# A change to a kernel

A Trainium2 kernel in raw Bass. Each change is traced through the code before it is run; then its result is given, and at the end why.

## The inputs

From the reference program:

~~~python
kernel_name = 'mk_conv_attn_hybrid_d4_conv_nchw1024_r4_160d8e'
~~~

The reference program's inputs, by name, type and shape:

~~~text
x: float32 [16, 256, 14, 14]
L0_conv_w1: float32 [64, 256, 1, 1]
L0_conv_b1: float32 [64]
L0_conv_g1: float32 [64]
L0_conv_be1: float32 [64]
L0_conv_w2: float32 [64, 64, 3, 3]
L0_conv_b2: float32 [64]
L0_conv_g2: float32 [64]
L0_conv_be2: float32 [64]
L0_conv_w3: float32 [256, 64, 1, 1]
L0_conv_b3: float32 [256]
L0_conv_g3: float32 [256]
L0_conv_be3: float32 [256]
L0_conv_residual_scale: float32 [1]
L1_conv_Wf: float32 [64, 256]
L1_conv_bf: float32 [64]
L1_conv_gf: float32 [64]
L1_conv_btf: float32 [64]
L1_conv_mf: float32 [64]
L1_conv_vf: float32 [64]
L1_conv_Wg: float32 [64, 256]
L1_conv_bg: float32 [64]
L1_conv_gg: float32 [64]
L1_conv_btg: float32 [64]
L1_conv_mg: float32 [64]
L1_conv_vg: float32 [64]
L1_conv_Wh: float32 [64, 256]
L1_conv_bh: float32 [64]
L1_conv_Wv: float32 [256, 64]
L1_conv_bv: float32 [256]
L2_attn_w_attn: float32 [256, 768]
L2_attn_b_attn: float32 [768]
L2_attn_w_proj: float32 [256, 256]
L2_attn_b_proj: float32 [256]
L2_ffn_norm_w: float32 [256]
L2_ffn_wq: float32 [256, 512]
L2_ffn_keys: float32 [8, 64, 2, 32]
L2_ffn_expert_down: float32 [4096, 256]
L2_ffn_expert_up: float32 [4096, 256]
L3_attn_Wq: float32 [256, 128]
L3_attn_Wk: float32 [256, 128]
L3_attn_Wv: float32 [256, 128]
L3_attn_Wout: float32 [128, 256]
L3_attn_bout: float32 [256]
L3_ffn_router_w: float32 [256, 8]
L3_ffn_w1: float32 [8, 256, 1024]
L3_ffn_b1: float32 [8, 1024]
L3_ffn_w2: float32 [8, 1024, 256]
L3_ffn_b2: float32 [8, 256]
~~~

## The kernel

This version passes the check below. Parts that the changes do not touch are left out, as marked.

~~~python
import concourse.bass as bass
from concourse import mybir
from contextlib import ExitStack
F32 = mybir.dt.float32
BF16 = mybir.dt.bfloat16
U32 = mybir.dt.uint32
ALU = mybir.AluOpType
ACT = mybir.ActivationFunctionType
LN_EXP = "natural_log_exp_and_others"
AX_X = mybir.AxisListType.X
LN_EPS, RMS_EPS = 1e-5, 1e-5
P = 128
B, C, HI, WI = 16, 256, 14, 14
HW = HI * WI
NT = B * HW
KC = C // P
TH = HW // 2
def wait(eng, semaphore, value):
    if isinstance(value, int) and value <= 0:
        return
    eng.wait_ge(semaphore, value)
# ... lines 22 to 26 left out
class Chain:
    def __init__(self, eng, semaphore):
        self.eng, self.sem = eng, semaphore
        self.base, self.k, self.start, self.per = 0, 0, 0, None
    def turn(self, n, units=1):
        if isinstance(n, int) and n == 0:
            self.start, self.k = self.k, 0
            self.base = self.start
        else:
            if self.per is None:
                self.per = self.k
            assert self.k == self.per and self.per % units == 0
            self.base, self.k = self.start + n * (self.per // units), 0
    def step(self, ins):
        ins.then_inc(self.sem, 1)
        self.k += 1
    def wait(self, but=0):
        self.eng.wait_ge(self.sem, self.base + self.k - but)
# ... lines 45 to 55 left out
    def sb(self, name, shape, dt=F32):
        return self.ctx.enter_context(self.nc.sbuf_tensor(f"{self.name}_{name}", shape, dt))
    def ps(self, name, shape=(P, 512), dt=F32):
        return self.ctx.enter_context(self.nc.psum_tensor(f"{self.name}_{name}_ps", list(shape), dt))
    def sem(self, name):
        s = self.nc.alloc_semaphore(f"{self.name}_{name}")
        self.sems.append(s)
        return s
# ... lines 64 to 67 left out
def constants(nc, S):
    ident = S.sb("ident", [P, P])
# ... lines 70 to 196 left out
def l0_conv(nc, x_dram, w, x, ident):
# ... lines 198 to 210 left out
    with Scope(nc, "l0") as S:
# ... lines 212 to 250 left out
        LOW, HIGH = slice(0, MID), slice(MID, P)
# ... lines 252 to 345 left out
        def _(act):
# ... lines 347 to 356 left out
            for j, c in enumerate(ORDER):
                dst = padded_rows(c)[LOW, :, 1:1 + HI, 1:1 + WI]
                nc.scalar.activation(dst, cps[c][LOW, 0:N].rearrange("p (b h w) -> p b h w", b=IPC, h=HI),
                                     ACT.Relu, scale=scale[LOW, 0:1], bias=shift[LOW, 0:1]).then_inc(padded_low, 1)
# ... lines 361 to 367 left out
            for c in range(NPAIR):
                nc.scalar.activation(y2[:, c, :].rearrange("p (r w) -> p r w", w=WI),
                                     cps[c][:, 0:IPC * NW].rearrange("p (r w) -> p r w", w=RW)[:, :, 0:WI],
                                     ACT.Relu, scale=scale[:, 1:2], bias=shift[:, 1:2]).then_inc(act2_done, 1)
            for i in range(HELD):
                act.wait_ge(conv3_done, i + 1)
                nc.scalar.activation(y3[:, i, :], bank3(i)[:, 0:N], ACT.Copy).then_inc(y3_out, 1)
            rstd_of(2, slice(2, 4), 4)
            for i, (c, k, h) in enumerate(TILES):
                act.wait_ge(sum_done, i + 1)
                nc.scalar.activation(x_tile(i), y3[:, i, :], ACT.Relu, bias=shift3[:, k:k + 1]).then_inc(res_done, 1)
            act.wait_ge(res_done, len(TILES))
        @block.vector
        def _(dve):
# ... lines 382 to 387 left out
            nc.vector.tensor_copy(w1t[:, :, :].rearrange("p k (d m) -> p k d m", d=2),
                                  cps[7][:, 0:KC * MID].rearrange("p (k m) -> p k m", k=KC).unsqueeze(2).broadcast_to([P, KC, 2, MID])).then_inc(w1_ready, 1)
# ... lines 390 to 415 left out
            affine(0, slice(0, 1), gam1, bet1).then_inc(aff_ready, 1)
# ... lines 417 to 433 left out
            nc.vector.tensor_tensor(mv[:, 1, 1:2], mv[:, 1, 1:2], dev[:, :], ALU.add).then_inc(var_ready, 1)
            centre(slice(1, 2), bias2, mv[:, 1:2, 0])
            affine(1, slice(1, 2), gam2, bet2).then_inc(aff_ready, 1)
# ... lines 437 to 452 left out
            nc.vector.tensor_scalar(shift3[:, :], shift[:, 2:4], rsc[:, 4:5], None, ALU.mult).then_inc(aff_ready, 1)
            dve.wait_ge(aff_ready, 3)
            for i, (c, k, h) in enumerate(TILES):
                src = y3[:, i, :] if i < HELD else bank3(i)[:, 0:N]
                nc.vector.scalar_tensor_tensor(y3[:, i, :], src, scale3[:, k:k + 1], x_tile(i), ALU.mult, ALU.add).then_inc(sum_done, 1)
def l1_attention(nc, x, expert_in, out_rows, w, ident):
# ... lines 459 to 461 left out
    with Scope(nc, "l1") as S:
# ... lines 463 to 487 left out
        w_in, consts, w_turned, w_ready = S.sem("w_in"), S.sem("consts"), S.sem("w_turned"), S.sem("w_ready")
# ... lines 489 to 508 left out
        def _(sp):
# ... lines 510 to 517 left out
            def body(n, p):
                wait(sp, h_done, n - 1)
                sp.dma_start(xi[p][:, :, :], image(x, n)).then_inc(xi_in[p], 16)
                for rows, width, top in ((expert_in, C + 2, 0), (out_rows, C, 1)):
                    sp.dma_start(rows[bass.ds(top + n * HW, HW), :].rearrange("(t q) d -> q t d", q=TH),
                                 blank[:, 0:width].unsqueeze(1).broadcast_to([TH, 2, width])).then_inc(blanked, 16)
# ... lines 524 to 531 left out
        def _(pe):
# ... lines 533 to 539 left out
            pe.wait_ge(w_ready, 1)
# ... lines 541 to 561 left out
            def turn(n, p):
                pe.wait_ge(pn_ready, n + 1)
                wait(pe, pt_ready, n - 1)
                for t in range(2):
                    for u in range(2):
                        mm = nc.tensor.transpose(pt_ps[p][0:TH, u * HW + t * TH:u * HW + (t + 1) * TH], pn[p][:, t, u * TH:(u + 1) * TH],
                                                 ident[0:TH, 0:TH])
                mm.then_inc(t_done, 1)
# ... lines 570 to 592 left out
        def _(act):
# ... lines 594 to 607 left out
            def mixed_out(n, p):
                act.wait_ge(h_done, n - p + 2)
                wait(act, z_done, n - 1)
                nc.scalar.activation(ht[p][:, :, :], h_ps[0:TH, 2 * p * MID:(2 * p + 2) * MID].rearrange("q (t m) -> q t m", t=2),
                                     ACT.Copy).then_inc(h_ready, 1)
# ... lines 613 to 615 left out
            def both(i, last):
# ... lines 617 to 627 left out
                for p in range(2):
# ... lines 629 to 631 left out
                    nc.scalar.activation(pt[p][:, :, :], pt_ps[p][0:TH, 0:2 * HW].rearrange("p (u t) -> p u t", u=2), ACT.Copy).then_inc(pt_ready, 1)
# ... lines 633 to 642 left out
        def _(dve):
            dve.wait_ge(w_turned, 1)
            nc.vector.tensor_copy(wt[:, :, :, :], a_ps[0][:, 0:KC * 3 * MID].rearrange("p (k j m) -> p k j m", k=KC, j=3))
            nc.vector.tensor_copy(wvt[:, :], a_ps[1][0:MID, 0:C]).then_inc(w_ready, 1)
            dve.wait_ge(w_in, 16 * N_W)
            dve.wait_ge(rstd_ready, 1)
            nc.vector.tensor_tensor(scale[:, :], col[:, :, 1], rstd[:, :], ALU.mult).then_inc(link_s, 1)
            nc.vector.tensor_tensor(tmp[:, :], col[:, :, 0], col[:, :, 3], ALU.subtract).then_inc(link_s, 1)
            dve.wait_ge(link_s, 2)
            nc.vector.tensor_tensor(tmp[:, :], tmp[:, :], scale[:, :], ALU.mult).then_inc(link_s, 1)
            dve.wait_ge(link_s, 3)
            nc.vector.tensor_tensor(shift[:, :], tmp[:, :], col[:, :, 2], ALU.add).then_inc(aff_ready, 1)
            def both(i):
                for p in range(2):
# ... lines 657 to 660 left out
                    nc.vector.tensor_scalar(nm[p][:, :], inv[p][:, :], -SCALE, None, ALU.mult).then_inc(max_done, 1)
# ... lines 662 to 678 left out
def attention(nc, name, x, mean_w, ident, heads, causal, q_scale, out_scale, load_w, w_out, b_qkv, b_out):
# ... lines 680 to 712 left out
    with Scope(nc, name) as S:
# ... lines 714 to 747 left out
        w_ready, b_done, b_ready = S.sem("w_ready"), S.sem("b_done"), S.sem("b_ready")
# ... lines 749 to 772 left out
        def _(sp):
# ... lines 774 to 792 left out
            for n in range(-LEAD_A, B):
# ... lines 794 to 800 left out
                if a < B:
# ... lines 802 to 808 left out
                    for s, (dst, loads) in enumerate(((stq[a % NB], q_loads), (stk[a % NB], k_loads))):
                        sp.wait_ge(dumped[p][s], 16 * (a // 2 + 1))
                        for g0, g1, j0, j1 in loads:
# ... lines 812 to 814 left out
                            sp.dma_start(dst[g0 * D:g1 * D, :, :].rearrange("r h t -> r (h t)"), src).then_inc(stacked[a % NB], 16)
# ... lines 816 to 818 left out
        def _(pool):
            def add_halves(i):
                wait(pool, mean_done, i - 1)
                xi = image(x, i)
                nc.gpsimd.tensor_tensor(xs[i % 2][:, :], xi[:, 0, :], xi[:, 1, :], ALU.add).then_inc(summed, 1)
            def add_squares(i):
                pool.wait_ge(squared, i + 1)
                wait(pool, var_done, i)
                nc.gpsimd.tensor_tensor(ss[:, :], sq[:, 0, :], sq[:, 1, :], ALU.add).then_inc(sq_summed, 1)
# ... lines 828 to 832 left out
            def constants_in():
                nc.gpsimd.tensor_copy(ident_b[:, :], ident[0:TH, 0:TH]).then_inc(consts, 1)
# ... lines 835 to 863 left out
        def _(pe):
# ... lines 865 to 894 left out
            def turn_max(n):
# ... lines 896 to 898 left out
                nc.tensor.transpose(io_ps[1][0:2 * heads, 0:TH], mx[n % 2][:, :, :].rearrange("p h t -> p (h t)"),
                                    ident[0:TH, 0:TH]).then_inc(m_turned, 1)
# ... lines 901 to 957 left out
            for n in range(-LEAD_N, B + 1):
                i_n, a, s = n + LEAD_N, n + LEAD_A, n + LEAD_S
                if n == -LEAD_A:
                    pe.wait_ge(w_in, 16 * n_w)
                    pe.wait_ge(w_ready, 2)
# ... lines 963 to 973 left out
                if n == 0:
                    pe.wait_ge(filled, 2 * NB)
                    if b_qkv is not None:
                        pe.wait_ge(b_ready, 1)
# ... lines 978 to 1004 left out
        def _(act):
# ... lines 1006 to 1016 left out
            def projected(a, s):
# ... lines 1018 to 1020 left out
                if b_qkv is None:
                    nc.scalar.activation(full[s][:, :], io_ps[s][:, 0:MT * HW], ACT.Copy, scale=scale).then_inc(full_ready[s], 1)
# ... lines 1023 to 1055 left out
            ins.then_inc(w_ready, 1)
# ... lines 1057 to 1082 left out
        def _(dve):
            chain = Chain(dve, own)
            def centre(i):
                dve.wait_ge(mean_done, i + 1)
                wait(dve, v_done, i - 1)
                nc.vector.tensor_tensor(xn[i % 2][:, :, :], image(x, i), ln_ps[:, 0:HW].unsqueeze(1).broadcast_to([P, KC, HW]),
                                        ALU.subtract).then_inc(centred, 1)
            def scale(i):
                dve.wait_ge(rstd_ready, i + 1)
                nc.vector.tensor_tensor(xn[i % 2][:, :, :], xn[i % 2][:, :, :], rstd[:, :].unsqueeze(1).broadcast_to([P, KC, HW]),
                                        ALU.mult).then_inc(normed, 1)
# ... lines 1094 to 1100 left out
            def cut_rest(a, s):
# ... lines 1102 to 1104 left out
                nc.vector.tensor_tensor(pieces[s][:, 2, :], rest[s][:, :], pieces[s][:, 1, :], ALU.subtract).then_inc(cut[s], 1)
            def cut_max(n):
# ... lines 1107 to 1112 left out
                nc.vector.scalar_tensor_tensor(mrow[n % 2][:, 1, :], top, -1.0, mrow[n % 2][:, 0, :], ALU.mult, ALU.subtract).then_inc(m_cut, 1)
# ... lines 1114 to 1121 left out
            def normalize(n, b):
# ... lines 1123 to 1125 left out
                nc.vector.scalar_tensor_tensor(o[n % 2][:, b, :], o_ps[:, 0:HW], out_scale, rinv[e % 2][:, :], ALU.mult, ALU.mult).then_inc(o_ready, 1)
            def add_out(n):
                dve.wait_ge(proj_done, n + 1)
                for k in range(KC):
                    ins = nc.vector.scalar_tensor_tensor(image(x, n)[:, k, :], io_ps[1][:, k * HW:(k + 1) * HW], bo[:, k:k + 1],
                                                         image(x, n)[:, k, :], ALU.add, ALU.add)
                ins.then_inc(x_done, 1)
# ... lines 1133 to 1137 left out
            ins.then_inc(w_ready, 1)
            for n in range(-LEAD_N, B + 1):
                i_n, a, s = n + LEAD_N, n + LEAD_A, n + LEAD_S
                if n == -1:
                    dve.wait_ge(c_in, 16 * n_c)
                    if b_qkv is not None:
                        dve.wait_ge(b_done, 1)
                        nc.vector.scalar_tensor_tensor(bo[:, :], o_ps[:, 0:KC], out_scale, bo[:, :], ALU.mult, ALU.add).then_inc(b_ready, 1)
                        dve.wait_ge(b_ready, 1)
# ... lines 1147 to 1186 left out
def peer_ffn(nc, x, xn_dram, mean_w, w, ident):
    NH, NK, DK, TOP = 8, 64, 32, 16
    G16 = 2 * NH
    NP = NH * TOP
    TT = 128
    NTILE = 2
    CT = NTILE * TT
    NCHUNK = NT // CT
    HH, PP = NTILE * NH, NTILE * NP
    J = 32
    HT = TT // 2
    NHB = 2 * NTILE
    GT = HT // 4
    R = 4
# ... lines 1201 to 1205 left out
    with Scope(nc, "peer") as S:
# ... lines 1207 to 1209 left out
        oh_a = [S.sb(f"oh_a{p}", [P, HT, P], BF16) for p in range(2)]
        oh_h = [S.sb(f"oh_h{p}", [P, HT, J], BF16) for p in range(2)]
        oh_l = [S.sb(f"oh_l{p}", [P, HT, J], BF16) for p in range(2)]
# ... lines 1213 to 1220 left out
        v16, i16 = S.sb("v16", [TT, NTILE * G16, TOP]), S.sb("i16", [TT, NTILE * G16, TOP], U32)
        cv = sc[0]
        starts_b, ranks_b = S.sb("starts_b", [TT, TOP, TOP], BF16), S.sb("ranks_b", [TT, TOP, TOP], BF16)
        flat = [oh_a[p][0:TT, :, :].rearrange("t r k -> t (r k)") for p in range(2)]
        sel = [flat[p][:, 0:TOP * PP].rearrange("t (a k) -> t a k", a=TOP) for p in range(2)]
        def behind(p, word, words, dt):
            o = TOP * PP + 2 * word
            return flat[p][:, o:o + 2 * words].bitcast(dt)
        t1, t2, t3 = (behind(0, i * PP, PP, F32) for i in range(3))
        bits, col = behind(0, 3 * PP, PP, U32), behind(0, 4 * PP, PP, U32)
        pos_b, col_b = behind(0, 5 * PP, PP // 2, BF16), behind(0, 5 * PP + PP // 2, PP // 2, BF16)
        f16 = behind(0, 6 * PP, PP, F32).rearrange("t (h a) -> t h a", a=TOP)
        p16 = behind(0, 7 * PP, PP, U32).rearrange("t (h a) -> t h a", a=TOP)
# ... lines 1234 to 1240 stand in the diff
        sim_ps = [S.ps(f"sim{p}") for p in range(2)]
        tr_ps, out_ps = S.ps("tr"), S.ps("out")
        w_in, d_in, w_turned = S.sem("w_in"), S.sem("d_in"), S.sem("w_turned")
# ... lines 1244 to 1257 stand in the diff
        xn = up[:, :, :].rearrange("p j d -> p (j d)")[:, 0:KC * NT].rearrange("p (k t) -> p k t", k=KC)
        room = dt[:, :, :, :].rearrange("p k j e -> p (k j e)")
        def spot(o, n=1):
            return room[:, o * N:(o + n) * N]
        sq = [spot(2 * p, 2).rearrange("p (k t) -> p k t", k=KC) for p in range(2)]
        xs, ss, lnv, rs = ([spot(4 + 2 * i + p) for p in range(2)] for i in range(4))
        eps_col, nw = room[:, 12 * N:12 * N + 1], room[:, 12 * N + 1:12 * N + 1 + KC]
        mean_ps, var_ps = x_ps[0:2], x_ps[2:4]
        summed, mean_ready, centred, squared = S.sem("summed"), S.sem("mean_ready"), S.sem("centred"), S.sem("squared")
        sq_summed, var_ready, ln_ready, rs_ready = S.sem("sq_summed"), S.sem("var_ready"), S.sem("ln_ready"), S.sem("rs_ready")
        normed, stored, nw_loaded, eps_set = S.sem("normed"), S.sem("stored"), S.sem("nw_loaded"), S.sem("eps_set")
# ... lines 1269 to 1275 stand in the diff
            return dram.rearrange("(i h j) d -> h i j d", h=2, j=J)[h]
        def chunks(eng, chunk):
            for p in range(2):
                chunk(p, p, CT, CT)
            with eng.Fori(1, NCHUNK // 2 - 1) as i:
                for p in range(2):
                    chunk(2 * i + p, p, CT, CT)
            for p in range(2):
                chunk(NCHUNK - 2 + p, p, CT, CT if p == 0 else REST)
            chunk(NCHUNK, 0, REST, 0)
        def tile_rows(tokens):
            return [min(TT, tokens - t0) for t0 in range(0, tokens, TT)]
        @block.sync
        def _(sp):
# ... lines 1290 to 1306 left out
            for p in range(2):
                sp.dma_start(xc[p][:, :, :], xn_dram[:, :, p * CT:(p + 1) * CT].rearrange("k p t -> p k t")).then_inc(xc_in[p], 16)
# ... lines 1309 to 1315 left out
            def body(i):
                for p in range(2):
                    n = 2 * i + p
                    sp.wait_ge(h_done, NPAIR * (n + 1))
                    sp.dma_start(xc[p][:, :, :], xn_dram[:, :, bass.ds((n + 2) * CT, CT)].rearrange("k p t -> p k t")).then_inc(xc_in[p], 16)
            steps(sp, NCHUNK // 2 - 1, body)
            sp.wait_ge(h_done, NPAIR * (NCHUNK - 1))
            sp.dma_start(xc[0][:, :, 0:REST], xn_dram[:, :, NCHUNK * CT:NT].rearrange("k p t -> p k t")).then_inc(xc_in[0], 16)
        @block.gpsimd
        def _(pool):
# ... lines 1326 to 1332 left out
            def candidates(n, t):
                pool.wait_ge(halves_done, NTILE * n + t + 1)
# ... lines 1335 to 1337 left out
                for a0, na, nb in CAND:
# ... lines 1339 to 1344 left out
                    else:
                        out = out.rearrange("t h (a b) -> t h a b", a=na)
                        v1 = v1.unsqueeze(3).broadcast_to([TT, NH, na, nb])
                        v2 = v2.unsqueeze(2).broadcast_to([TT, NH, na, nb])
                    nc.gpsimd.tensor_tensor(out, v1, v2, ALU.add).then_inc(cand_ready, 1)
                    o += na * nb
            def index_steps(n):
                nc.gpsimd.tensor_copy(i16f, i16[:, :, :]).then_inc(i16_copied, 1)
                pool.wait_ge(i16_copied, n + 1)
                for half in range(2):
                    entries = i16f.rearrange("t (h w) a -> t w a h", w=2)[:, half, :, :]
                    nc.gpsimd.tensor_tensor(step16[:, half, 1:TOP, :], entries[:, 1:TOP, :], entries[:, 0:TOP - 1, :],
                                            ALU.subtract).then_inc(steps_ready, 1)
                    nc.gpsimd.tensor_copy(step16[:, half, 0, :], entries[:, 0, :]).then_inc(steps_ready, 1)
            def weigh(n, jp, cols):
# ... lines 1360 to 1368 stand in the diff
                for jp in range(NPAIR):
                    weigh(n, jp, now)
                    if jp in tables:
# ... lines 1372 to 1377 stand in the diff
            def mean(n):
                pe.wait_ge(summed, n + 1)
                wait(pe, centred, n - 1)
                nc.tensor.matmul(mean_ps[n % 2][:, 0:N], mean_w[:, :], xs[n % 2], start=True, stop=True).then_inc(mean_ready, 1)
            def variance(n):
# ... lines 1383 to 1385 left out
            def queries(n, p, cols):
                if isinstance(n, int) and n == 0:
                    pe.wait_ge(normed, 1)
                    source = xn
                else:
# ... lines 1391 to 1396 stand in the diff
                                              source[:, k, 0:cols], start=(k == 0), stop=(k == KC - 1))
                mm.then_inc(q_done, 1)
            def scores(n, t, rows):
                pe.wait_ge(q_ready, n + 1)
                if t > 0:
                    pe.wait_ge(sim_ready, NTILE * n + t)
                for m in range(4):
                    mm = nc.tensor.matmul(sim_ps[m // 2][0:rows, (m % 2) * 4 * NK:(m % 2 + 1) * 4 * NK], qt[:, m, t * TT:t * TT + rows],
                                          keys_b[:, m, :], start=True, stop=True)
                mm.then_inc(sim_done, 1)
            def hidden(n, p, cols):
                for jp in range(NPAIR):
                    b = jp % 4
                    if jp < 4:
                        pe.wait_ge(m_copied, 4 * NHB * n + 4 * (cols // HT) - 3 + jp)
                    else:
                        pe.wait_ge(gelu_done, NPAIR * n + jp - 3)
                    for jj in range(2):
                        for k in range(KC):
# ... lines 1416 to 1428 stand in the diff
                    if hb == 0:
                        wait(pe, gelu_done, NPAIR * n - 3 + q)
                    else:
                        pe.wait_ge(m_copied, 4 * NHB * n + 4 * (hb - 1) + q + 1)
                    for i in range(GT):
                        t = q * GT + i
                        nc.tensor.matmul(x_ps[q][:, i * J:(i + 1) * J], oh_a[hb % 2][:, t, :], oh_h[hb % 2][:, t, :], start=True, stop=False)
                        mm = nc.tensor.matmul(x_ps[q][:, i * J:(i + 1) * J], oh_a[hb % 2][:, t, :], oh_l[hb % 2][:, t, :], start=False, stop=True)
                    mm.then_inc(m_done, 1)
            def experts_out(n, cols, next_rows):
                wait(pe, x_done, n)
                for m in range(KC):
                    for j in range(J):
                        if m == 0 and j % 2 == 0:
# ... lines 1443 to 1452 stand in the diff
            mm.then_inc(w_turned, 1)
            for n in range(2):
                mean(n)
            for n in range(NLN):
                variance(n)
                if n + 2 < NLN:
                    mean(n + 2)
                if n == 1:
                    queries(0, 0, CT)
                if n == 3:
                    pe.wait_ge(keys_ready, 1)
                    scores(0, 0, TT)
# ... lines 1465 to 1468 left out
            for s in range(J // JS):
                pe.wait_ge(d_in, 32 * (s + 1))
                for r in range(4):
# ... lines 1472 to 1474 left out
                    for jj in range(2):
                        for k in range(KC):
                            j = 2 * r + jj
                            mm = nc.tensor.transpose(x_ps[i % 4][:, (2 * jj + k) * P:(2 * jj + k + 1) * P],
                                                     stage[s % 2][:, j * C + k * P:j * C + (k + 1) * P], ident[:, :])
# ... lines 1480 to 1487 stand in the diff
                    scatter(n, hb)
                    if hb == 0 and then > 0:
                        queries(n + 1, 1 - p, then)
                    if 0 < hb <= len(next_rows):
                        scores(n + 1, hb - 1, next_rows[hb - 1])
                hidden(n, p, now)
                experts_out(n, now, next_rows)
            chunks(pe, chunk)
        @block.scalar
        def _(act):
# ... lines 1498 to 1514 left out
            def score_out(n, t, rows):
                act.wait_ge(sim_done, NTILE * n + t + 1)
                for b in range(2):
                    ins = nc.scalar.activation(sc[t][0:rows, 8 * b:8 * b + 8, :], sim_ps[b][0:rows, :].rearrange("p (g k) -> p g k", g=8), ACT.Copy)
                ins.then_inc(sim_ready, 1)
# ... lines 1520 to 1532 left out
            for i in range(16):
                act.wait_ge(w_turned, i + 2)
                nc.scalar.activation(dt[:, :, 2 * i:2 * i + 2, :].rearrange("p k j e -> p j k e"),
                                     x_ps[i % 4][:, :].rearrange("p (j k e) -> p j k e", j=2, k=KC), ACT.Copy).then_inc(w_out, 1)
            def scattered(n, hb):
                for q in range(4):
                    act.wait_ge(m_done, 4 * NHB * n + 4 * hb + q + 1)
                    ts = slice(hb * HT + q * GT, hb * HT + (q + 1) * GT)
                    nc.scalar.activation(g[:, :, ts], x_ps[q][:, 0:GT * J].rearrange("p (t j) -> p j t", j=J), ACT.Copy).then_inc(m_copied, 1)
            def hidden_out(n, cols):
                for jp in range(NPAIR):
                    act.wait_ge(h_done, NPAIR * n + jp + 1)
# ... lines 1545 to 1560 stand in the diff
                for hb in range(now // HT):
                    scattered(n, hb)
                    if hb == 0 and then > 0:
                        wait(act, g_done, NPAIR * n)
                        query_out(n + 1, then)
# ... lines 1566 to 1573 stand in the diff
            def add_halves(n):
                wait(dve, mean_ready, n - 1)
                xt = tok(x, n)
                nc.vector.tensor_tensor(xs[n % 2], xt[:, 0, :], xt[:, 1, :], ALU.add).then_inc(summed, 1)
            def centre(n):
                dve.wait_ge(mean_ready, n + 1)
                nc.vector.tensor_tensor(tok(xn, n), tok(x, n), mean_ps[n % 2][:, 0:N].unsqueeze(1).broadcast_to([P, KC, N]),
                                        ALU.subtract).then_inc(centred, 1)
            def add_squares(n):
                dve.wait_ge(squared, n + 1)
                wait(dve, var_ready, n - 1)
                nc.vector.tensor_tensor(ss[n % 2], sq[n % 2][:, 0, :], sq[n % 2][:, 1, :], ALU.add).then_inc(sq_summed, 1)
# ... lines 1586 to 1661 left out
            def top_halves(n, t, rows):
                dve.wait_ge(sim_ready, NTILE * n + t + 1)
                nc.vector.memset(pad[:, 1 + t:2 + t], 0.0)
                groups = slice(t * G16, (t + 1) * G16)
                top16(v16[0:rows, groups, :], i16[0:rows, groups, :], [sc[t][0:rows, q, :] for q in range(G16)])
                chain.wait()
                nc.vector.memset(pad[:, 3 + t:4 + t], 0.0).then_inc(halves_done, 1)
            def make_codes(n, tiles):
                rows = tiles[0]
                chain.wait()
                wait(dve, m_done, 4 * NHB * n)
                for t in range(len(tiles)):
                    dve.wait_ge(cand_ready, len(CAND) * (NTILE * n + t + 1))
# ... lines 1675 to 1687 stand in the diff
                chain.step(nc.vector.tensor_scalar(t2, pos_b, 40.0, -4.0, ALU.is_ge, ALU.mult))
                chain.step(nc.vector.tensor_scalar(t3, pos_b, 56.0, -3.0, ALU.is_ge, ALU.mult))
                reached(0, pos_b, starts_b)
                chain.wait(but=1)
                chain.step(nc.vector.tensor_tensor(t1, t1, t2, ALU.add))
# ... lines 1693 to 1696 left out
                chain.step(nc.vector.scalar_tensor_tensor(bits, t1, 15.0, t3, ALU.add, ALU.add))
# ... lines 1698 to 1710 left out
                fold(0, 1, i1)
                chain.wait(but=1)
                times_steps(1)
                for size in (H, H // 2, H // 4, 1):
                    chain.wait()
                    fold(1, size, i2)
                chain.wait()
# ... lines 1718 to 1747 stand in the diff
                nc.vector.tensor_tensor(xs, xs, out_ps[:, 0:KC * CT].rearrange("p (k t) -> p k t", k=KC)[:, :, 0:cols], ALU.add).then_inc(x_done, 1)
            for t in range(NTILE):
                top_halves(0, t, TT)
            make_codes(0, tile_rows(CT))
            def chunk(n, p, now, then):
# ... lines 1753 to 1766 stand in the diff
                    make_codes(n + 1, tile_rows(then))
            chunks(dve, chunk)
            add_out(NCHUNK, REST)
def moe_ffn(nc, x, expert_in, out_rows, y_dram, mean_w, w, ident):
    E, F = 8, 1024
# ... lines 1772 to 1782 left out
    with Scope(nc, "moe") as S:
# ... lines 1784 to 1788 left out
        rows = S.sb("rows", [P, NTILES, CW])
# ... lines 1790 to 1795 left out
        before = [S.sb(f"before{p}", [P, PAD + NTILES, E]) for p in range(2)]
# ... lines 1797 to 1810 left out
        bank = [S.ps(f"b{q}") for q in range(8)]
# ... lines 1812 to 1820 left out
        scored, turned, own, var_ready = S.sem("scored"), S.sem("turned"), S.sem("own"), S.sem("var_ready")
# ... lines 1822 to 1901 left out
        def _(pe):
# ... lines 1903 to 1907 left out
            nc.tensor.transpose(bank[5][:, E * KF:E * KF + E * KC], b2_rows[:, :], ident[0:E * KC, 0:E * KC]).then_inc(b1_turned, 1)
            for g in range(NG):
# ... lines 1910 to 1914 left out
                for j in group(g):
# ... lines 1916 to 1918 left out
                    mm.then_inc(turned, 1)
# ... lines 1920 to 1986 left out
        def _(act):
# ... lines 1988 to 1990 left out
            nc.scalar.activation(b2[:, :], bank[5][:, E * KF:E * KF + E * KC], ACT.Copy).then_inc(b1_ready, 1)
# ... lines 1992 to 2010 left out
            def experts(i, last):
                for p in range(2):
                    e = 2 * i + p
                    wait(act, y_done, KC * (e - 1))
                    for f in range(KF):
                        act.wait_ge(h_done, KF * e + f + 1)
                        nc.scalar.activation(h[p][:, f, :], a_ps[f % 4][:, 0:CAP], ACT.Relu, bias=b1[:, bass.ds(e * KF + f, 1)]).then_inc(h_ready, 1)
# ... lines 2018 to 2025 left out
        def _(dve):
# ... lines 2027 to 2033 left out
            nc.vector.tensor_tensor(centred[:, :, :], router[:, :, :], col_mean[:, :].unsqueeze(1).broadcast_to([P, KC, E]),
                                    ALU.subtract).then_inc(router_ready, 1)
# ... lines 2036 to 2038 left out
            def spread(g):
                js = group(g)
                for j in js:
                    dve.wait_ge(turned, min(j // 2 * 2 + 2, NTILES))
                    chain.step(nc.vector.bn_stats(stats[:, j, :], row_ps(j)))
                chain.wait()
                for j in js:
                    ins = nc.vector.bn_aggr(mv[:, j, :], stats[:, j:j + 1, :])
                ins.then_inc(var_ready, 1)
            def shifts(g):
# ... lines 2049 to 2051 left out
                nc.vector.scalar_tensor_tensor(shift[:, a:b], mv[:, a:b, 0], -1.0, rs[:, a:b], ALU.mult, ALU.mult).then_inc(shift_ready, 1)
# ... lines 2053 to 2060 left out
            nc.vector.tensor_tensor(dist[:, :, :], logits, each(best), ALU.subtract).then_inc(dist_ready, 1)
# ... lines 2062 to 2077 left out
            nc.vector.tensor_tensor(dist[:, :, :], dist[:, :, :], each(rs), ALU.mult).then_inc(dist_ready, 1)
# ... lines 2079 to 2108 left out
            def slots_out(e, p):
                for s in range(4):
                    dve.wait_ge(y_turned, 2 * e + s // 2 + 1)
                    nc.vector.tensor_scalar(y[p][:, s, :], t_ps[s // 2][0:ST, (s % 2) * C:(s % 2 + 1) * C], gates[p][:, s:s + 1], None,
                                            ALU.mult).then_inc(y_ready, 1)
            def experts(i):
                for p in range(2):
# ... lines 2116 to 2118 left out
                    nc.vector.scalar_tensor_tensor(token_f[:, :], ein[p][:, :, C], 0.0, vacant[:, bass.ds(e, 1), :].rearrange("p o s -> p (o s)"),
                                                   ALU.is_equal, ALU.mult).then_inc(token_step, 1)
                    dve.wait_ge(token_step, 2 * e + 1)
                    nc.vector.tensor_tensor(token_f[:, :], token_f[:, :], ein[p][:, :, C], ALU.add).then_inc(token_step, 1)
# ... lines 2123 to 2128 left out
                    for k in range(KC):
                        dve.wait_ge(y_done, KC * e + k + 1)
                        wait(dve, y_turned, 2 * e)
                        nc.vector.tensor_scalar(yt[:, k, :], y_ps[k][:, 0:CAP], b2[:, bass.ds(e * KC + k, 1)], None, ALU.add).then_inc(yt_ready, 1)
# ... lines 2133 to 2140 left out
def network(nc, w, y_dram):
    with Scope(nc, "net") as S:
        ident, mean_w = constants(nc, S)
# ... lines 2144 to 2174 left out
~~~

## The check

Each version is built for the chip and then run in the instruction-level simulator with its race detector on. The run must end, and the outputs must be finite and agree with the reference within bounds. A version can fail by a data race, a semaphore race, a deadlock, NaN or inf, wrong values, a read of memory that it has not written, or a refusal by the build. The simulator fills memory that was never written with NaN and refuses most reads of bytes that still belong to an earlier tile.

## Change 1, to the kernel above

~~~diff
--- before.py
+++ after.py
@@ -1234,7 +1234,9 @@
         i16f = behind(1, 0, 2 * PP, F32).rearrange("t (g a) -> t g a", a=TOP)
         step16 = behind(1, 2 * PP, PP, BF16).rearrange("t (w a h) -> t w a h", w=2, a=TOP)
         i1, i2 = t2, t3
-        codes = behind(1, 3 * PP, 3 * PP, F32).rearrange("t (s k) -> t s k", s=3)
+        codes = behind(1, 3 * PP, 2 * PP, F32).rearrange("t (s k) -> t s k", s=2)
+        w_all, w_high, w_low = (behind(1, (5 + i) * PP, PP, F32) for i in range(3))
+        w_rounded = behind(1, 7 * PP, PP // 2, BF16)
         a_t, b_t = S.sb("a_t", [P, CT, R], BF16), S.sb("b_t", [P, CT, R], BF16)
         wh_t, wl_t = S.sb("wh_t", [P, CT, R], BF16), S.sb("wl_t", [P, CT, R], BF16)
         x_ps = [S.ps(f"x{p}") for p in range(4)]
@@ -1244,14 +1246,16 @@
         w_out = S.sem("w_out")
         xc_in = [S.sem(f"xc_in{p}") for p in range(2)]
         q_done, q_ready, sim_done, sim_ready = S.sem("q_done"), S.sem("q_ready"), S.sem("sim_done"), S.sem("sim_ready")
-        codes_ready, tr_done, tr_ready, wl_ready = S.sem("codes_ready"), S.sem("tr_done"), S.sem("tr_ready"), S.sem("wl_ready")
+        codes_ready, tr_done, a_ready, b_ready = S.sem("codes_ready"), S.sem("tr_done"), S.sem("a_ready"), S.sem("b_ready")
+        found, rounded, w_split, low_made, w_tr_done, w_ready = (
+            S.sem(name) for name in ("found", "rounded", "w_split", "low_made", "w_tr_done", "w_ready"))
         oh_ready, h_done, gelu_done, m_done, g_done = S.sem("oh_ready"), S.sem("h_done"), S.sem("gelu_done"), S.sem("m_done"), S.sem("g_done")
         m_copied = S.sem("m_copied")
         halves_done, cand_ready = S.sem("halves_done"), S.sem("cand_ready")
         i16_copied, steps_ready = S.sem("i16_copied"), S.sem("steps_ready")
         out_done, x_done, own, keys_ready = S.sem("out_done"), S.sem("x_done"), S.sem("own"), S.sem("keys_ready")
         iota_done = S.sem("iota_done")
-        pad = S.sb("pad", [1, 1 + 3 * NTILE])
+        pad = S.sb("pad", [1, 2 + 3 * NTILE])
         block = S.block()
         N = 392
         NLN = NT // N
@@ -1269,7 +1273,7 @@
         def tok(t, n):
             return t[:, :, n * N:(n + 1) * N]
         NPAIR = J // 2
-        TURN_AT = J // 2
+        WEIGHTS_AT, TURN_AT = (0, J - 1), (1, J // 2 - 1)
         JS = 8
         stage = [g[:, 0:10, :].rearrange("p j t -> p (j t)")[:, 0:JS * C], g[:, 10:20, :].rearrange("p j t -> p (j t)")[:, 0:JS * C]]
         def by_halves(dram, h):
@@ -1360,9 +1364,13 @@
                 pool.wait_ge(gelu_done, NPAIR * n + jp + 1)
                 pair = g[:, 2 * jp:2 * jp + 2, 0:cols]
                 nc.gpsimd.tensor_tensor(pair, pair, act_out[jp % 2][:, :, 0:cols], ALU.mult).then_inc(g_done, 1)
+            def low_parts(n):
+                pool.wait_ge(w_split, n + 1)
+                nc.gpsimd.tensor_tensor(w_low, w_all, w_high, ALU.subtract).then_inc(low_made, 1)
             for t in range(NTILE):
                 candidates(0, t)
             index_steps(0)
+            low_parts(0)
             def chunk(n, p, now, then):
                 tables = dict(zip((5, 11), range(len(tile_rows(then)))))
                 pool.wait_ge(m_copied, 4 * NHB * n + 4 * (now // HT))
@@ -1372,6 +1380,7 @@
                         candidates(n + 1, tables[jp])
                 if then > 0:
                     index_steps(n + 1)
+                    low_parts(n + 1)
             chunks(pool, chunk)
         @block.tensor
         def _(pe):
@@ -1391,6 +1400,7 @@
                     pe.wait_ge(xc_in[p], 8 * (n - p) + 16)
                     source = xc[p]
                 wait(pe, sim_ready, NTILE * n)
+                wait(pe, w_ready, n)
                 for m in range(4):
                     for k in range(KC):
                         mm = nc.tensor.matmul(sim_ps[m // 2][:, (m % 2) * CT:(m % 2) * CT + cols], wq[:, k, m * P:(m + 1) * P],
@@ -1416,13 +1426,21 @@
                             mm = nc.tensor.matmul(x_ps[b][:, jj * CT:jj * CT + cols], dt[:, k, 2 * jp + jj, :], xc[p][:, k, 0:cols],
                                                   start=(k == 0), stop=(k == KC - 1))
                     mm.then_inc(h_done, 1)
-            def turn(n, t, rows):
-                pe.wait_ge(codes_ready, n + 1)
-                wait(pe, tr_ready, NTILE * n + t)
-                wait(pe, wl_ready, NTILE * n + t)
-                for s in range(3):
-                    mm = nc.tensor.transpose(tr_ps[:, s * TT:s * TT + rows], codes[0:rows, s, t * NP:(t + 1) * NP], ident[0:rows, 0:rows])
-                mm.then_inc(tr_done, 1)
+            def turn_weights(n, tiles):
+                pe.wait_ge(low_made, n + 1)
+                pe.wait_ge(sim_ready, NTILE * n + len(tiles))
+                for s, source in enumerate((w_high, w_low)):
+                    for t, rows in enumerate(tiles):
+                        mm = nc.tensor.transpose(sim_ps[0][:, (s * NTILE + t) * TT:(s * NTILE + t) * TT + rows],
+                                                 source[0:rows, t * NP:(t + 1) * NP], ident[0:rows, 0:rows])
+                mm.then_inc(w_tr_done, 1)
+            def turn(n, tiles):
+                wait(pe, a_ready, NTILE * n)
+                for t, rows in enumerate(tiles):
+                    for s in (1, 0):
+                        pe.wait_ge(codes_ready, 2 * n + 2 - s)
+                        nc.tensor.transpose(tr_ps[:, (2 * t + s) * TT:(2 * t + s) * TT + rows],
+                                            codes[0:rows, s, t * NP:(t + 1) * NP], ident[0:rows, 0:rows]).then_inc(tr_done, 1)
             def scatter(n, hb):
                 pe.wait_ge(oh_ready, NHB * n + hb + 1)
                 for q in range(4):
@@ -1443,10 +1461,12 @@
                             pe.wait_ge(g_done, NPAIR * n + j // 2 + 1)
                         mm = nc.tensor.matmul(out_ps[:, m * CT:m * CT + cols], up[:, j, m * P:(m + 1) * P], g[:, j, 0:cols],
                                               start=(j == 0), stop=(j == J - 1))
-                        if m == KC - 1 and j == TURN_AT:
-                            for t, rows in enumerate(next_rows):
-                                turn(n + 1, t, rows)
-                mm.then_inc(out_done, 1)
+                        if m == KC - 1 and j == J - 1:
+                            mm.then_inc(out_done, 1)
+                        if (m, j) == WEIGHTS_AT and next_rows:
+                            turn_weights(n + 1, next_rows)
+                        if (m, j) == TURN_AT and next_rows:
+                            turn(n + 1, next_rows)
             pe.wait_ge(w_in, 16 * 2)
             for m in range(4):
                 mm = nc.tensor.transpose(tr_ps[:, m * NK:(m + 1) * NK], keys_n[:, m * P:(m + 1) * P], ident[0:NK, 0:NK])
@@ -1480,8 +1500,8 @@
                     mm.then_inc(w_turned, 1)
             pe.wait_ge(w_out, 16)
             pe.wait_ge(w_in, 16 * 4)
-            for t in range(NTILE):
-                turn(0, t, TT)
+            turn_weights(0, [TT] * NTILE)
+            turn(0, [TT] * NTILE)
             def chunk(n, p, now, then):
                 next_rows = tile_rows(then)
                 for hb in range(now // HT):
@@ -1545,16 +1565,29 @@
                     wait(act, g_done, NPAIR * n + jp - 1)
                     nc.scalar.activation(act_out[jp % 2][:, :, 0:cols], x_ps[jp % 4][:, 0:2 * CT].rearrange("p (j t) -> p j t", j=2)[:, :, 0:cols],
                                          ACT.Gelu).then_inc(gelu_done, 1)
-            def turned(n, t, rows):
-                act.wait_ge(tr_done, NTILE * n + t + 1)
-                ts = slice(t * TT, t * TT + rows)
-                if t == 0:
-                    wait(act, oh_ready, NHB * n)
-                for dst, c in ((wh_t, 2), (a_t, 0), (b_t, 1)):
-                    ins = nc.scalar.activation(dst[:, ts, :], tr_ps[:, c * TT:c * TT + rows].unsqueeze(2).broadcast_to([P, rows, R]), ACT.Copy)
-                ins.then_inc(tr_ready, 1)
-            for t in range(NTILE):
-                turned(0, t, TT)
+            def split_weights(n):
+                act.wait_ge(found, n + 1)
+                fv = f16.rearrange("t h k -> t (h k)")
+                nc.scalar.activation(w_rounded, fv, ACT.Relu).then_inc(rounded, 1)
+                nc.scalar.activation(w_all, fv, ACT.Relu)
+                act.wait_ge(rounded, n + 1)
+                nc.scalar.activation(w_high, w_rounded, ACT.Copy).then_inc(w_split, 1)
+            def weights_out(n, cols):
+                act.wait_ge(w_tr_done, n + 1)
+                wait(act, oh_ready, NHB * n)
+                for s, dst in enumerate((wh_t, wl_t)):
+                    ins = nc.scalar.activation(dst[:, 0:cols, :], sim_ps[0][:, s * CT:s * CT + cols].unsqueeze(2).broadcast_to([P, cols, R]), ACT.Copy)
+                ins.then_inc(w_ready, 1)
+            def turned(n, tiles):
+                for t, rows in enumerate(tiles):
+                    ts = slice(t * TT, t * TT + rows)
+                    for i, (dst, c, ready) in enumerate(((b_t, 1, b_ready), (a_t, 0, a_ready))):
+                        act.wait_ge(tr_done, 2 * NTILE * n + 2 * t + i + 1)
+                        nc.scalar.activation(dst[:, ts, :], tr_ps[:, (2 * t + c) * TT:(2 * t + c) * TT + rows].unsqueeze(2).broadcast_to([P, rows, R]),
+                                             ACT.Copy).then_inc(ready, 1)
+            split_weights(0)
+            weights_out(0, CT)
+            turned(0, [TT] * NTILE)
             def chunk(n, p, now, then):
                 next_rows = tile_rows(then)
                 wait(act, out_done, n)
@@ -1566,8 +1599,10 @@
                     if 0 < hb <= len(next_rows):
                         score_out(n + 1, hb - 1, next_rows[hb - 1])
                 hidden_out(n, now)
-                for t, rows in enumerate(next_rows):
-                    turned(n + 1, t, rows)
+                if then > 0:
+                    split_weights(n + 1)
+                    weights_out(n + 1, then)
+                turned(n + 1, next_rows)
             chunks(act, chunk)
         @block.vector
         def _(dve):
@@ -1675,13 +1710,12 @@
                     nc.vector.memset(pad[:, 5 + t:6 + t], 0.0)
                     hs = slice(t * NH, (t + 1) * NH)
                     top16(f16[0:rows, hs, :], p16[0:rows, hs, :], [cv[0:rows, h, :] for h in range(t * NH, (t + 1) * NH)])
-                fv = f16.rearrange("t h k -> t (h k)")
                 pv = p16.rearrange("t h k -> t k h")
                 def by_rank(m):
                     return m.rearrange("t (k h) -> t k h", h=HH)
                 chain.wait()
-                wait(dve, tr_done, NTILE * n)
-                chain.step(nc.vector.tensor_scalar(codes[:, 2, :], fv, 0.0, None, ALU.max))
+                nc.vector.memset(pad[:, 7:8], 0.0).then_inc(found, 1)
+                wait(dve, tr_done, 2 * NTILE * n)
                 chain.step(nc.vector.tensor_copy(by_rank(pos_b), pv))
                 chain.wait()
                 chain.step(nc.vector.tensor_scalar(t1, pos_b, 16.0, -8.0, ALU.is_ge, ALU.mult))
@@ -1718,30 +1752,28 @@
                 chain.step(nc.vector.tensor_scalar(t1, i2, 32.0, 64.0, ALU.is_ge, ALU.mult))
                 chain.wait()
                 row, column = (codes[:, c, :].rearrange("t (h k) -> t k h", k=TOP) for c in range(2))
-                nc.vector.tensor_tensor(row, by_rank(t1), by_rank(i1), ALU.add)
                 nc.vector.scalar_tensor_tensor(column, by_rank(t1), -0.5, by_rank(i2), ALU.mult, ALU.add).then_inc(codes_ready, 1)
-            def low_weights(n, t, rows):
-                dve.wait_ge(tr_ready, NTILE * n + t + 1)
-                ts = slice(t * TT, t * TT + rows)
-                nc.vector.tensor_tensor(wl_t[:, ts, :], tr_ps[:, 2 * TT:2 * TT + rows].unsqueeze(2).broadcast_to([P, rows, R]),
-                                        wh_t[:, ts, :], ALU.subtract).then_inc(wl_ready, 1)
+                nc.vector.tensor_tensor(row, by_rank(t1), by_rank(i1), ALU.add).then_inc(codes_ready, 1)
             def one_hots(n, hb):
                 q = hb % 2
                 wait(dve, m_done, 16 * n + 4 * (hb - 1))
-                if hb % 2 == 0:
-                    dve.wait_ge(wl_ready, NTILE * n + hb // 2 + 1)
                 ts = slice(hb * HT, (hb + 1) * HT)
                 def spread(v, columns):
                     return v[:, ts, :].unsqueeze(2).broadcast_to([P, HT, columns // R, R])
                 def number(columns):
                     return iota_f[:, 0:columns].rearrange("p (r s) -> p r s", s=R).unsqueeze(1).broadcast_to([P, HT, columns // R, R])
-                def view(m):
-                    return m[:, :, :].rearrange("p t (r s) -> p t r s", s=R)
-                nc.vector.tensor_tensor(view(oh_a[q]), spread(a_t, P), number(P), ALU.is_equal)
-                chain.step(nc.vector.tensor_tensor(view(oh_l[q]), spread(b_t, J), number(J), ALU.is_equal))
+                def view(m, columns):
+                    return m[:, :, 0:columns].rearrange("p t (r s) -> p t r s", s=R)
+                if hb % 2 == 0:
+                    dve.wait_ge(b_ready, NTILE * n + hb // 2 + 1)
+                chain.step(nc.vector.tensor_tensor(view(oh_l[q], J), spread(b_t, J), number(J), ALU.is_equal))
+                if hb % 2 == 0:
+                    dve.wait_ge(a_ready, NTILE * n + hb // 2 + 1)
+                nc.vector.tensor_tensor(view(oh_a[q], P), spread(a_t, P), number(P), ALU.is_equal)
+                dve.wait_ge(w_ready, n + 1)
                 chain.wait()
-                nc.vector.tensor_tensor(view(oh_h[q]), view(oh_l[q]), spread(wh_t, J), ALU.mult)
-                nc.vector.tensor_tensor(view(oh_l[q]), view(oh_l[q]), spread(wl_t, J), ALU.mult).then_inc(oh_ready, 1)
+                nc.vector.tensor_tensor(view(oh_h[q], J), view(oh_l[q], J), spread(wh_t, J), ALU.mult)
+                nc.vector.tensor_tensor(view(oh_l[q], J), view(oh_l[q], J), spread(wl_t, J), ALU.mult).then_inc(oh_ready, 1)
             def add_out(n, cols):
                 dve.wait_ge(out_done, n + 1)
                 xs = x[:, :, bass.ds(n * CT, cols)]
@@ -1753,14 +1785,12 @@
                 if p == 0 and now == CT:
                     chain.turn(n, 2)
                 tiles, n_hb = tile_rows(now), now // HT
-                low_weights(n, 0, tiles[0])
-                one_hots(n, 0)
-                if len(tiles) > 1:
-                    low_weights(n, 1, tiles[1])
-                if not (isinstance(n, int) and n == 0):
-                    add_out(n - 1, CT)
-                for hb in range(1, n_hb):
+                for hb in range(n_hb):
+                    if hb == 1:
+                        dve.wait_ge(tr_done, 2 * NTILE * n + 2 * len(tiles))
                     one_hots(n, hb)
+                    if hb == min(2, n_hb - 1) and not (isinstance(n, int) and n == 0):
+                        add_out(n - 1, CT)
                 if then > 0:
                     for t, rows in enumerate(tile_rows(then)):
                         top_halves(n + 1, t, rows)
~~~

### Trace

1. Hunks in order.
- Buffers: `codes` shrinks to two planes. `w_all`, `w_high`, `w_low` and `w_rounded` are placed in `flat[1]`, which is `oh_a[1]`.
- Semaphores: `tr_ready` and `wl_ready` go; `a_ready`, `b_ready`, `found`, `rounded`, `w_split`, `low_made`, `w_tr_done` and `w_ready` come. `pad` grows by one column.
- `WEIGHTS_AT`, `TURN_AT` replace the single index.
- Pool: `low_parts` after `index_steps`.
- PE: `queries` waits `w_ready`; `turn_weights` writes `sim_ps[0]`; `turn` writes four column blocks of `tr_ps`, one `tr_done` each; `out_done` moves inside the loop.
- ACT: `split_weights`, `weights_out`, `turned` with a wait per block.
- DVE: `found`, two `codes_ready` per chunk, reordered `one_hots`, a `tr_done` wait at hb 1, `add_out` moved.

2. Space in `flat[1]`. PP = 256, so `behind` starts at element 4096 of 64·128 = 8192. `step16` takes words 512–767, `codes` 768–1279, `w_all` 1280, `w_high` 1536, `w_low` 1792–2047. The last element is 4096 + 2·2048 = 8192, an exact fit. `w_rounded` starts at word 1792, so it aliases `w_low`. Is it dead when Pool writes `w_low`? `w_high` reads `w_rounded` and carries `w_split`; Pool waits `w_split, n + 1`. Closed by that wait. `pad[:, 7:8]` fits the 8 columns.

3. Who orders `f16` before ACT? DVE runs `top16`, then `chain.wait()`, then the memset with `found`. The inside of `top16` is left out, but the old `fv` read leaned on the same `chain.wait()`. ACT waits `found, n + 1`. `w_all` has no increment of its own; the later `w_high` on the same FIFO engine carries `w_split`, and SBUF operands and a Relu are legal for ACT. The ACT read of `w_rounded` is covered by `rounded`. In the REST chunk (64 rows) the unused rows of `f16` hold old 0/1 one-hot bits, finite and never transposed.

4. Overwriting of `oh_a`. `one_hots(n, 0)` writes `oh_a[0]`, where `f16` lives. ACT's reads precede `a_ready` on its queue, and DVE waits `a_ready, 2n + 1` first. `one_hots(n, 1)` writes `oh_a[1]`, which holds `codes` and `w_*`; `tr_done` ≥ 4n + 4 shows all four code transposes finished, and the weight transposes were issued earlier on PE, whose matmuls complete in program order. Closed. In the reverse direction, `make_codes(n + 1)` waits `m_done` 16(n+1).

5. `wh_t`, `wl_t`: `weights_out(n)` waits `oh_ready, NHB * n`, so all earlier readers are done, and `turned` follows it on ACT. DVE waits `w_ready, n + 1` before multiplying.

6. Counts. NT = 3136, CT = 256, so chunks 0 to 11 are full and chunk 12 has 64 tokens, one tile. `tr_done` rises by 4 per full chunk: for n = 0 the values are 1 (b, t0), 2 (a, t0), 3, 4; ACT's `2*NTILE*n + 2t + i + 1` gives 1, 2, 3, 4. At n = 5: 21 to 24. At n = 12: 49, 50. `codes_ready`: column is increment 2n + 1, row 2n + 2; PE asks `2n + 2 - s`, so s = 1 gets 2n + 1. These agree. All increments of each semaphore come from one engine.

7. Deadlock? In chunk n, PE at (0, 31) waits `low_made(n+1)`. Pool needs `w_split`, ACT needs `found`, DVE needs `m_done` of chunk n and the candidates Pool makes at jp 5 and 11. None depends on PE's remaining output matmuls; all `hidden` work is already issued. `turn(n+1)` needs `codes_ready`, for which DVE needs `steps_ready`, issued by Pool before `low_parts`. `add_out(n-1)` at hb 2 needs `out_done` n, from the previous PE chunk, and `one_hots` 0 to 2 come before `experts_out(n)` waits `x_done, n`. At n = 12, min(2, 0) = 0, so `add_out(11)` still runs. No cycle.

8. `sim_ps[0]`: `turn_weights` waits `sim_ready` for all tiles, issues up to four transposes (512 fp32 columns, one full bank) and increments once on the last. ACT reads after that; the next `queries` waits `w_ready, n`. Here the bank has one engine at a time.

9. `tr_ps` is a single bank: `S.ps("tr")` is [128, 512] fp32. Is it treated the same way? PE:
`nc.tensor.transpose(tr_ps[:, (2 * t + s) * TT:...], ...).then_inc(tr_done, 1)` for every block. Only the entry wait `a_ready, NTILE * n` guards ACT's reads, and it concerns the previous chunk. ACT waits only for its own block:
`act.wait_ge(tr_done, 2 * NTILE * n + 2 * t + i + 1)`.
Run n = 0. DVE finishes column: `codes_ready` = 1. PE writes columns 128–255, `tr_done` = 1. ACT, idle at `tr_done >= 1`, begins reading columns 128–255, expanded to 512 elements, on all 128 partitions. Meanwhile DVE finishes row, `codes_ready` = 2, and PE writes columns 0–127 of the same bank and partitions, then 384–511 and 256–383. No PE wait in between looks at `b_ready` or `a_ready` of this chunk. So the transposes of blocks 2 to 4 are unordered with ACT's read of block 1, and likewise later pairs.

10. Does disjointness of columns save it? The Trainium skill's PSUM page says a TensorE write and a ScalarE read in one bank and 32-partition quadrant at once raise `PSUM_COLLISION`, at disjoint columns too, and that guarding goes by bank, not address. The removed code did that: `turn` waited `tr_ready` and `wl_ready` for tile t before the next tile, with one `tr_done` per tile. Elsewhere the kernel waits for a whole bank: `act.wait_ge(h_done, n - p + 2)` in `mixed_out`, and `min(j // 2 * 2 + 2, NTILES)` in `spread`.

11. Is overlap real or only possible? By the ScalarE page an ACTIVATE of 512 elements takes about 186 + 427 ns; a 128-column transpose is far shorter, and at n = 0 the row operation of 256 elements finishes soon after the column one. ACT is only waiting at that point once `weights_out(0)` is done; if ACT is late, it finds all four done. Unordered either way; in time, likely in at least some chunks, since t = 1's blocks follow directly.

12. Weighing. Buffers, counts, aliasing and the wait cycle all close. What remains open is the `tr_ps` bank: PE writes the next blocks while ACT is free to read the first. The values would come out right by address, so the expected failure is the race detector's bank conflict between a transpose in `turn` and an activation in `turned`, first at chunk 0.

Verdict before the run: it fails with a data race (chance of passing: 15 in 100).

### Result

The version failed with a data race.

~~~text
PsumBankConflict: PSUM bank conflict (core 0): Activation READ(peer_tr_ps) and the earlier PE WRITE(peer_tr_ps) both use PSUM bank 6, partitions 0-31, and nothing orders them: the earlier instruction is PE instruction #3043 and engine Activation is only synchronized with PE instructions through #3040.
Prior Instruction I-7951 :  PE Matmult wait:S[peer_codes_ready]>=2 out=[dt.float32@peer_tr_ps_set+256:[[512, 128], [1, 128]]] in=[dt.float32@net_ident_set:[[128, 128], [1, 128]], dt.float32@peer_oh_a1_set+2944:[[4096, 128], [1, 128]]] start_tensor_calc=True stop_tensor_calc=True is_transpose=True tile_size=(128, 128) tile_position=(0, 0)  update:S[peer_tr_done]++1
Current Instruction I-12860 : ACT Activation wait:S[peer_tr_done]>=1 out=[dt.bfloat16@peer_b_t_set:[[1024, 128], [1, 512]]] in=[dt.float32@peer_tr_ps_set+128:[[512, 128], [1, 128], [0, 4]], 0, 1, 0] func=ActivationFunctionType.Copy  update:S[peer_b_ready]++1
~~~

## Trying a fix

Step 9 found it: the code-row transpose behind `peer_codes_ready` >= 2 writes `peer_tr_ps` in bank 6 while ACT, released by `peer_tr_done` >= 1, reads columns 128 onward. ACT must await every transpose of its chunk; waiting inside the loop leaves the empty last call alone.

~~~diff
--- before.py
+++ after.py
@@ -1582,6 +1582,6 @@
                 for t, rows in enumerate(tiles):
                     ts = slice(t * TT, t * TT + rows)
-                    for i, (dst, c, ready) in enumerate(((b_t, 1, b_ready), (a_t, 0, a_ready))):
-                        act.wait_ge(tr_done, 2 * NTILE * n + 2 * t + i + 1)
+                    for dst, c, ready in ((b_t, 1, b_ready), (a_t, 0, a_ready)):
+                        act.wait_ge(tr_done, 2 * NTILE * n + 2 * len(tiles))
                         nc.scalar.activation(dst[:, ts, :], tr_ps[:, (2 * t + c) * TT:(2 * t + c) * TT + rows].unsqueeze(2).broadcast_to([P, rows, R]),
                                              ACT.Copy).then_inc(ready, 1)
~~~

ACT now reads `tr_ps` only at 4n + 4, or 50 in chunk 12, when every transpose of the chunk has finished; the next `turn` waits `a_ready`, so the bank has one user at a time. PE waits for no ACT read inside a chunk, so no cycle appears. With no tiles the loop adds no wait. `sim_ps[0]` is already guarded whole. The remaining risk is a later fault in left-out lines, hidden by this early stop. Chance of passing: 87 in 100.

The patched version passed the check.

The run confirms that the wait for the whole chunk removes the conflict; the patched version was not run on a chip. It cures the fault but gives up copying one block while later blocks are transposed. "ACT must await every transpose" is too strong: PE could wait on ACT instead. "PE waits for no ACT read inside a chunk" holds for `turn`, not `hidden`, which waits `m_copied` and `gelu_done`.

## Why change 1 failed

The Trainium skill's PSUM page counts a TensorE write against a ScalarE read by bank and 32-partition quadrant, so disjoint columns do not help. Before the change, `turn` raised `tr_done` once per tile and waited `tr_ready` and `wl_ready` before the next. A chip would be harmed where the accesses overlap in time: the page reports `PSUM_COLLISION` and wrong data in colliding reads. That overlap was not run on a chip.

The trace in hindsight. The forecast of a data race at chunk 0 was right. Steps 9 and 10 decided it and hold.

The message's pair is the first read with the fourth transpose; step 9 covers it among "blocks 2 to 4". Step 11's view that overlap is "likely" was a guess on timing; the detector needed only missing order. Step 12's "The values would come out right by address" does not hold for a chip where a read collides, as said above. Step 3 rested on left-out lines inside `top16`.

The patched version keeps the aliasing, `found`, `w_ready` and `add_out` arrangements of steps 2 to 8, and the check raised nothing against them there. In step 8's bank, `sim_ps[0]`, all the weight transposes of a chunk finish before `weights_out` reads them, by one increment on the last. The patched version gives `tr_ps` the same order by keeping an increment per transpose and having ACT wait for the count of them all.

To carry over. When one completion count for a PSUM bank is split into a count per block, check that no later access by another engine to the same bank and 32-partition quadrant is unordered with the read of an earlier block; disjoint columns do not help.
